# A change to a kernel

A Trainium2 kernel in Tile for eight cores. Each change is traced through the code before it is run; then its result is given, and at the end why.

## The inputs

From the reference program:

~~~python
kernel_name = 'mk_adj_resnorm_d4_adj_r2_918bee'
~~~

The reference program's inputs, by name, type and shape, before any split over the cores:

~~~text
x: bfloat16 [32, 256, 128]
adj: bfloat16 [32, 256, 256]
L0_gnn_W_t: bfloat16 [128, 128]
L0_gnn_b_t: bfloat16 [128]
L0_gnn_W_h: bfloat16 [128, 128]
L0_gnn_theta: bfloat16 [128, 128]
L1_gnn_eps: bfloat16 [1]
L1_gnn_W1: bfloat16 [128, 256]
L1_gnn_b1: bfloat16 [256]
L1_gnn_W2: bfloat16 [256, 128]
L1_gnn_b2: bfloat16 [128]
L2_gnn_w_se: bfloat16 [3, 128]
L2_gnn_b_se: bfloat16 [3]
L2_gnn_conv1_w: bfloat16 [128, 128, 1]
L2_gnn_bn1_g: bfloat16 [128]
L2_gnn_bn1_b: bfloat16 [128]
L2_gnn_bn1_m: bfloat16 [128]
L2_gnn_bn1_v: bfloat16 [128]
L2_gnn_conv2_w: bfloat16 [128, 128, 17]
L2_gnn_bn2_g: bfloat16 [128]
L2_gnn_bn2_b: bfloat16 [128]
L2_gnn_bn2_m: bfloat16 [128]
L2_gnn_bn2_v: bfloat16 [128]
L2_gnn_w_msg: bfloat16 [128, 128]
L2_gnn_b_msg: bfloat16 [128]
L2_gnn_w_ih: bfloat16 [384, 256]
L2_gnn_b_ih: bfloat16 [384]
L2_gnn_w_hh: bfloat16 [384, 128]
L2_gnn_b_hh: bfloat16 [384]
L3_gnn_W_q: bfloat16 [128, 128]
L3_gnn_W_k: bfloat16 [128, 128]
L3_gnn_W_v: bfloat16 [128, 128]
L3_gnn_W_e: bfloat16 [8, 1]
L3_gnn_W_o: bfloat16 [128, 128]
~~~

## The kernel

This version passes the check below.

~~~python
import ml_dtypes
import numpy as np
from concourse import bass, mybir
BF = mybir.dt.bfloat16
F32 = mybir.dt.float32
ACT = mybir.ActivationFunctionType
ALU = mybir.AluOpType
AX = mybir.AxisListType
NBAT = 4
NB = 1
NG = NBAT // NB
W = NB * 256
NBLK = NB * 2
NEG = -1.0e30
def input_shard_spec():
    c = ("core_a", "core_b", "hbm")
    return {"x": (c, None, None), "adj": (c, None, None)}
def _consts():
    bf = ml_dtypes.bfloat16
    eye = np.eye(128, dtype=np.float32)
    C = eye - 1.0 / 128
    J = np.full((128, 128), 1.0 / 128, np.float32)
    I3 = 3.0 * eye
    I2 = np.zeros((128, 2, 64), np.float32)
    for k in range(128):
        I2[k, :, k % 64] = 1.0
    pm = np.zeros((128, 2), np.float32)
    for k in range(128):
        pm[k, (k // 16) % 2] = 1.0
    big = np.concatenate([eye, C, J, I3, I2.reshape(128, 128), pm], axis=1)
    return big.astype(bf)
def kernel(tc, ins, outs):
    nc = tc.nc
    out = outs[0]
    from contextlib import ExitStack
    es = ExitStack()
    with es:
        const = es.enter_context(tc.tile_pool(name="const", bufs=1))
        wk = es.enter_context(tc.tile_pool(name="wk", bufs=4))
        ps = es.enter_context(tc.tile_pool(name="ps", bufs=8, space=bass.MemoryType.PSUM))
        def ct(shape, dt, name):
            return const.tile(shape, dt, name=name, tag=name)
        def psum(name="p", dt=F32):
            n = 512 if dt == F32 else 1024
            return ps.tile([128, n], dt, name=name, tag="p")
        mm = nc.tensor.matmul
        cst = ct([128, 642], BF, "cst")
        cdram = nc.inline_tensor(_consts(), name="cst_table")
        x_sb = ct([128, NBAT, 2, 128], BF, "x_sb")
        adj_sb = ct([128, NBAT, 512], BF, "adj_sb")
        xr = ins["x"][:, :, :].rearrange("b (p q) d -> p b q d", q=2)
        ar = ins["adj"][:, :, :].rearrange("b (p q) m -> p b (q m)", q=2)
        w_h = ct([128, 128], BF, "w_h")
        w_t = ct([128, 128], BF, "w_t")
        theta = ct([128, 128], BF, "theta")
        btc = ct([128, 1], BF, "btc")
        ld = nc.sync.dma_start
        ldA = nc.scalar.dma_start
        ld(out=adj_sb[:, 0:1], in_=ar[:, 0:1])
        ldA(out=cst[:], in_=cdram[:])
        ldA(out=x_sb[:, 0:2], in_=xr[:, 0:2])
        ld(out=w_t[:], in_=ins["L0_gnn_W_t"][:, :])
        ldA(out=theta[:], in_=ins["L0_gnn_theta"][:, :])
        ld(out=adj_sb[:, 1:2], in_=ar[:, 1:2])
        ldA(out=w_h[:], in_=ins["L0_gnn_W_h"][:, :])
        ld(out=x_sb[:, 2:4], in_=xr[:, 2:4])
        ld(out=adj_sb[:, 2:4], in_=ar[:, 2:4])
        nc.gpsimd.dma_start(out=btc[:], in_=ins["L0_gnn_b_t"][:].rearrange("(d o) -> d o", o=1))
        VR = {}
        rows = ct([32, 128], BF, "rows")
        nc.vector.memset(rows[:], 0.0)
        order = [
            ("L1_gnn_b1", 2), ("L1_gnn_b2", 1),
            ("L2_gnn_bn1_g", 1), ("L2_gnn_bn1_b", 1), ("L2_gnn_bn1_m", 1), ("L2_gnn_bn1_v", 1),
            ("L2_gnn_bn2_g", 1), ("L2_gnn_bn2_b", 1), ("L2_gnn_bn2_m", 1), ("L2_gnn_bn2_v", 1),
            ("L2_gnn_b_ih", 3), ("L2_gnn_b_hh", 3),
        ]
        r = 0
        vec_dmas = []
        for nme, k in order:
            VR[nme] = r
            vec_dmas.append((rows[r:r + k, :], ins[nme][:].rearrange("(k d) -> k d", d=128)))
            r += k
        VR["w_se"] = r
        vec_dmas.append((rows[r:r + 3, :], ins["L2_gnn_w_se"][:, :]))
        w1 = ct([128, 256], BF, "w1")
        w2 = ct([128, 2, 128], BF, "w2")
        eps_b = ct([128, 1], BF, "eps_b")
        c1w = ct([128, 128], BF, "c1w")
        c2w = ct([128, 128, 17], BF, "c2w")
        wmsg = ct([128, 128], BF, "wmsg")
        wih = ct([128, 3, 256], BF, "wih")
        whh = ct([128, 3, 128], BF, "whh")
        wq = ct([128, 128], BF, "wq")
        wkk = ct([128, 128], BF, "wkk")
        wv = ct([128, 128], BF, "wv")
        wo = ct([128, 128], BF, "wo")
        we = ct([128, 8], BF, "we")
        bmsg = ct([128, 128], BF, "bmsg")
        nc.vector.memset(bmsg[:], 0.0)
        ld(out=w1[:], in_=ins["L1_gnn_W1"][:, :])
        ld(out=w2[:], in_=ins["L1_gnn_W2"][:, :].rearrange("(k p) d -> p k d", p=128))
        ld(out=c1w[:], in_=ins["L2_gnn_conv1_w"][:, :, :].rearrange("o i k -> o (i k)"))
        ld(out=c2w[:], in_=ins["L2_gnn_conv2_w"][:, :, :])
        for i, (o_, i_) in enumerate(vec_dmas):
            ld(out=o_, in_=i_)
            if i == 2:
                ld(out=eps_b[:], in_=ins["L1_gnn_eps"][:].rearrange("(o k) -> o k", o=1).broadcast_to([128, 1]))
        ld(out=wih[:], in_=ins["L2_gnn_w_ih"][:, :].rearrange("(k p) d -> p k d", p=128))
        ld(out=whh[:], in_=ins["L2_gnn_w_hh"][:, :].rearrange("(k p) d -> p k d", p=128))
        ld(out=wmsg[:], in_=ins["L2_gnn_w_msg"][:, :])
        ld(out=wq[:], in_=ins["L3_gnn_W_q"][:, :])
        ld(out=wkk[:], in_=ins["L3_gnn_W_k"][:, :])
        ld(out=wv[:], in_=ins["L3_gnn_W_v"][:, :])
        ld(out=wo[:], in_=ins["L3_gnn_W_o"][:, :])
        ld(out=we[:], in_=ins["L3_gnn_W_e"][:, :].rearrange("h o -> o h").broadcast_to([128, 8]))
        ld(out=bmsg[0:1, :], in_=ins["L2_gnn_b_msg"][:].rearrange("(o d) -> o d", o=1))
        ident = cst[:, 0:128]
        Cc = cst[:, 128:256]
        Jm = cst[:, 256:384]
        I3 = cst[:, 384:512]
        I2 = cst[:, 512:640]
        pmb = cst[:, 640:642]
        ones = ct([128, 128], BF, "ones")
        nc.vector.memset(ones[:], 1.0)
        h1p = ct([128, NBAT, 272], BF, "h1p")
        nc.vector.memset(h1p[:, :, 0:8], 0.0)
        nc.vector.memset(h1p[:, :, 264:272], 0.0)
        BDv = ct([128, NBAT, 4, 4, 34], BF, "BDv")
        U = ct([128, NBAT * 2, 64], BF, "U")
        def fills(b):
            if b == 0:
                nc.gpsimd.memset(U[:], 0.0)
                nc.gpsimd.memset(U[:, :, 11:13], 1.0)
                nc.gpsimd.memset(U[:, :, 41:43], 1.0)
            nc.gpsimd.memset(BDv[:, b], 0.0)
            nc.gpsimd.memset(BDv[0:64, b, :, :, 16:17], 1.0)
            nc.gpsimd.memset(BDv[64:128, b, :, :, 33:34], 1.0)
        pm = ct([128, 2], F32, "pm")
        nc.vector.tensor_copy(out=pm[:], in_=pmb)
        adjT = ct([128, NBAT, 2, 256], BF, "adjT")
        mskT = ct([128, NBAT, 2, 256], BF, "mskT")
        AM = ct([128, NBAT, 2, 2, 256], BF, "AM")
        xT = ct([128, NBAT * 256], BF, "xT")
        mhalf = ct([128, NBAT * 2], F32, "mhalf")
        nc.vector.memset(mhalf[:], -0.5)
        def rsq(dst, src, eps):
            n = dst.shape[1]
            t = wk.tile([128, n], F32, name="rq", tag="rq")
            nc.vector.tensor_scalar(out=t[:], in0=src, scalar1=eps, scalar2=None, op0=ALU.add)
            nc.gpsimd.tensor_tensor(out=dst, in0=t[:], in1=mhalf[:, 0:n], op=ALU.pow)
        degn = ct([128, NBAT * 2], F32, "degn")
        normn = ct([128, NBAT * 2], F32, "normn")
        xs = ct([128, NBAT * 2, 128], BF, "xs")
        def prep(g):
            b0 = g * NB
            nc.vector.tensor_reduce(
                out=degn[:, b0 * 2:b0 * 2 + NBLK],
                in_=adj_sb[:, b0:b0 + NB].rearrange("p b (q m) -> p (b q) m", q=2),
                axis=AX.X, op=ALU.add)
            rsq(normn[:, b0 * 2:b0 * 2 + NBLK], degn[:, b0 * 2:b0 * 2 + NBLK], 1e-6)
            for b in range(b0, b0 + NB):
                tp = psum("adjt", BF)
                for qm in range(2):
                    for qn in range(2):
                        o = (qm * 2 + qn) * 128
                        nc.tensor.transpose(
                            tp[:, o:o + 128],
                            adj_sb[:, b, qn * 256:(qn + 1) * 256].rearrange("p (m q) -> p q m", q=2)[:, qm, :],
                            ident)
                nc.vector.tensor_copy(out=adjT[:, b].rearrange("p q n -> p (q n)"), in_=tp[:, 0:512])
            tp = psum("xt", BF)
            for k in range(NBLK):
                nc.tensor.transpose(tp[:, k * 128:(k + 1) * 128], x_sb[:, b0 + k // 2, k % 2, :], ident)
            nc.scalar.copy(out=xT[:, b0 * 256:b0 * 256 + W], in_=tp[:, 0:W])
        def prep_mask():
            nc.vector.tensor_scalar(
                out=mskT[:], in0=adjT[:], scalar1=0.0, scalar2=NEG, op0=ALU.is_equal, op1=ALU.mult)
            for h in range(2):
                nc.sync.dma_start(out=AM[0:64, :, :, h, :], in_=adjT[h * 64:(h + 1) * 64])
                nc.sync.dma_start(out=AM[64:128, :, :, h, :], in_=mskT[h * 64:(h + 1) * 64])
        cols = ct([128, 32], F32, "cols")
        hb = ct([128, 8], F32, "hb")
        w_hn = ct([128, 128], BF, "w_hn")
        w2c = ct([128, 2, 128], BF, "w2c")
        I1 = ct([128, 128], BF, "I1")
        b2c = ct([128, 1], F32, "b2c")
        def prep_w0():
            nc.vector.tensor_scalar(out=hb[:, 0:1], in0=btc[:], scalar1=0.5, scalar2=None, op0=ALU.mult)
            nc.vector.tensor_scalar(out=w_hn[:], in0=w_h[:], scalar1=-1.0, scalar2=None, op0=ALU.mult)
        def col(nme, k=0):
            c = VR[nme] + k
            return cols[:, c:c + 1]
        def prep_w1():
            tp = psum("vt", BF)
            nc.tensor.transpose(tp[:, 0:32], rows[:], ident[0:32, 0:32])
            nc.vector.tensor_copy(out=cols[:], in_=tp[:, 0:32])
            sm = wk.tile([128, 2], F32, name="sm", tag="sm")
            nc.vector.tensor_reduce(out=sm[:], in_=w2[:], axis=AX.X, op=ALU.add)
            nc.vector.tensor_scalar(out=sm[:], in0=sm[:], scalar1=1.0 / 128, scalar2=None, op0=ALU.mult)
            for k in range(2):
                nc.vector.tensor_scalar(out=w2c[:, k, :], in0=w2[:, k, :], scalar1=sm[:, k:k + 1], scalar2=None, op0=ALU.subtract)
            e1 = wk.tile([128, 1], F32, name="e1", tag="e1")
            nc.vector.tensor_scalar(out=e1[:], in0=eps_b[:], scalar1=1.0, scalar2=None, op0=ALU.add)
            nc.vector.tensor_scalar(out=I1[:], in0=ident, scalar1=e1[:], scalar2=None, op0=ALU.mult)
            b2b = wk.tile([128, 1], BF, name="b2b", tag="b2b")
            nc.vector.tensor_copy(out=b2b[:], in_=col("L1_gnn_b2"))
            p = psum("b2")
            mm(p[:, 0:1], Cc, b2b[:], start=True, stop=True)
            nc.vector.tensor_copy(out=b2c[:], in_=p[:, 0:1])
        bnv = ct([128, 4], F32, "bnv")
        c1s = ct([128, 128], BF, "c1s")
        c1T = ct([128, 128], BF, "c1T")
        c2T = ct([128, 17, 128], BF, "c2T")
        wmT = ct([128, 128], BF, "wmT")
        wiT = ct([128, 2, 3, 128], BF, "wiT")
        whT = ct([128, 3, 128], BF, "whT")
        seT = ct([128, 3], BF, "seT")
        gb = ct([128, 4], F32, "gb")
        def prep_w2a():
            for i in (1, 2):
                o = (i - 1) * 2
                g_, b_, m_, v_ = (col("L2_gnn_bn%d_%s" % (i, z)) for z in "gbmv")
                rs = wk.tile([128, 1], F32, name="rs", tag="rs")
                rsq(rs[:], v_, 1e-5)
                nc.vector.tensor_tensor(out=bnv[:, o:o + 1], in0=rs[:], in1=g_, op=ALU.mult)
                t = wk.tile([128, 1], F32, name="rt", tag="rt")
                nc.vector.tensor_tensor(out=t[:], in0=m_, in1=bnv[:, o:o + 1], op=ALU.mult)
                nc.vector.tensor_tensor(out=bnv[:, o + 1:o + 2], in0=b_, in1=t[:], op=ALU.subtract)
            nc.vector.tensor_scalar(out=c1s[:], in0=c1w[:], scalar1=bnv[:, 0:1], scalar2=None, op0=ALU.mult)
            nc.vector.tensor_copy(out=seT[:], in_=cols[:, VR["w_se"]:VR["w_se"] + 3])
            bi, bh = VR["L2_gnn_b_ih"], VR["L2_gnn_b_hh"]
            t = wk.tile([128, 2], F32, name="gt", tag="gt")
            nc.vector.tensor_tensor(out=t[:], in0=cols[:, bi:bi + 2], in1=cols[:, bh:bh + 2], op=ALU.add)
            nc.vector.tensor_scalar(out=gb[:, 0:2], in0=t[:], scalar1=0.5, scalar2=None, op0=ALU.mult)
            nc.vector.tensor_copy(out=gb[:, 2:3], in_=cols[:, bi + 2:bi + 3])
            nc.vector.tensor_scalar(out=gb[:, 3:4], in0=cols[:, bh + 2:bh + 3], scalar1=0.5, scalar2=None, op0=ALU.mult)
        def tr_into(srcs, dst_flat, scale=None, eng=None):
            n = len(srcs)
            for s in range(0, n, 8):
                m = min(8, n - s)
                tp = psum("wt", BF)
                for k in range(m):
                    nc.tensor.transpose(tp[:, k * 128:(k + 1) * 128], srcs[s + k], ident)
                dst = dst_flat[:, s * 128:(s + m) * 128]
                if scale is not None:
                    nc.vector.tensor_scalar(out=dst, in0=tp[:, 0:m * 128], scalar1=scale, scalar2=None, op0=ALU.mult)
                else:
                    (eng or nc.vector.tensor_copy)(out=dst, in_=tp[:, 0:m * 128])
        def prep_w2b():
            tr_into([c1w_s[:] for c1w_s in (c1s,)], c1T[:])
            tr_into([wmsg[:]], wmT[:])
            c2f = c2T[:].rearrange("i t o -> i (t o)")
            for lo in range(0, 17, 4):
                hi = min(17, lo + 4)
                tr_into([c2w[:, :, t] for t in range(lo, hi)], c2f[:, lo * 128:hi * 128])
                yield
            for c in range(2):
                tr_into([wih[:, g, c * 128:(c + 1) * 128] for g in range(3)],
                        wiT[:, c].rearrange("i g o -> i (g o)"))
                yield
            tr_into([whh[:, g, :] for g in range(2)], whT[:, 0:2].rearrange("i g o -> i (g o)"))
            tr_into([whh[:, 2, :]], whT[:, 2], scale=0.5)
            yield
        wqT = ct([128, 128], BF, "wqT")
        wkT = ct([128, 128], BF, "wkT")
        wvT = ct([128, 128], BF, "wvT")
        woT = ct([128, 128], BF, "woT")
        WB = ct([128, 4, 128], BF, "WB")
        def prep_w3():
            tr_into([wq[:]], wqT[:], scale=0.25)
            tr_into([wkk[:]], wkT[:])
            tr_into([wv[:]], wvT[:])
            p = psum("wo")
            mm(p[:, 0:128], wo[:], Cc, start=True, stop=True)
            nc.vector.tensor_copy(out=woT[:], in_=p[:, 0:128])
            nc.vector.tensor_tensor(
                out=WB[0:64].rearrange("k g (a j) -> k g a j", a=2),
                in0=I2[0:64].rearrange("k (a j) -> k a j", a=2).unsqueeze(1).broadcast_to([64, 4, 2, 64]),
                in1=we[0:64].rearrange("k (g a) -> k g a", a=2).unsqueeze(3).broadcast_to([64, 4, 2, 64]),
                op=ALU.mult)
            nc.vector.tensor_copy(out=WB[64:128], in_=I2[64:128].unsqueeze(1).broadcast_to([64, 4, 128]))
        def bslice(g):
            return range(g * NB, (g + 1) * NB)
        def lnN(c_ps, dst, nm):
            ss = wk.tile([128, NBLK], F32, name="ss" + nm, tag="ss")
            junk = wk.tile([128, 128], BF, name="jk" + nm, tag="jk")
            for k in range(NBLK):
                nc.scalar.activation(out=junk[:], in_=c_ps[:, k * 128:(k + 1) * 128], func=ACT.Square,
                                     scale=float(128 ** -0.5), accum_out=ss[:, k:k + 1])
            rs = wk.tile([128, NBLK], F32, name="rsn" + nm, tag="rsn")
            rsq(rs[:], ss[:], 1e-5)
            nc.vector.tensor_tensor(
                out=dst, in0=c_ps[:, 0:W].rearrange("p (k d) -> p k d", d=128),
                in1=rs[:].unsqueeze(2).broadcast_to([128, NBLK, 128]), op=ALU.mult)
        st = {}
        def wt(shape, dt, nm):
            return wk.tile(shape, dt, name=nm, tag=nm)
        def rowscale(rs, nm):
            dg = wt([128, NBLK, 128], BF, "dg")
            for k in range(NBLK):
                nc.vector.tensor_scalar(out=dg[:, k, :], in0=ident, scalar1=rs[:, k:k + 1], scalar2=None, op0=ALU.mult)
            rb = psum("rb")
            mm(rb[:, 0:W], ones[:], dg[:].rearrange("p k n -> p (k n)"), start=True, stop=True)
            return rb
        def L0(g):
            b0 = g * NB
            gs = slice(b0 * 256, b0 * 256 + W)
            for k in range(NBLK):
                kk = b0 * 2 + k
                nc.vector.tensor_scalar(
                    out=xs[:, kk, :], in0=x_sb[:, b0 + k // 2, k % 2, :],
                    scalar1=normn[:, kk:kk + 1], scalar2=None, op0=ALU.mult)
            nrm = wt([128, W], F32, "nrm")
            nbp = rowscale(normn[:, b0 * 2:b0 * 2 + NBLK], "n")
            nc.scalar.copy(out=nrm[:], in_=nbp[:, 0:W])
            ap_ = psum("agg")
            for i, b in enumerate(bslice(g)):
                for q in range(2):
                    mm(ap_[:, i * 256:(i + 1) * 256], xs[:, b * 2 + q, :], adjT[:, b, q, :], start=q == 0, stop=q == 1)
            hs = wt([128, W], BF, "hs")
            nc.vector.tensor_tensor(out=hs[:], in0=ap_[:, 0:W], in1=nrm[:], op=ALU.mult)
            yield
            lg = psum("lg")
            mm(lg[:, 0:W], w_t[:], xT[:, gs], start=True, stop=True)
            t = wt([128, W], BF, "t0")
            nc.scalar.activation(out=t[:], in_=lg[:, 0:W], func=ACT.Tanh, scale=0.5, bias=hb[:, 0:1])
            gt = wt([128, W], BF, "g0")
            nc.vector.tensor_scalar(out=gt[:], in0=t[:], scalar1=0.5, scalar2=0.5, op0=ALU.mult, op1=ALU.add)
            yield
            het = psum("het")
            mm(het[:, 0:W], w_h[:], xT[:, gs], start=True, stop=True)
            Q = psum("Q")
            mm(Q[:, 0:W], w_hn[:], xT[:, gs], start=True, stop=False)
            mm(Q[:, 0:W], theta[:], hs[:], start=False, stop=True)
            yield
            u = wt([128, W], BF, "u0")
            nc.vector.tensor_tensor(out=u[:], in0=Q[:, 0:W], in1=gt[:], op=ALU.mult)
            o = wt([128, W], BF, "o0")
            nc.vector.tensor_tensor(out=o[:], in0=het[:, 0:W], in1=u[:], op=ALU.add)
            rl = wt([128, W], BF, "rl")
            nc.scalar.activation(out=rl[:], in_=o[:], func=ACT.Relu, scale=-1.0)
            ex = wt([128, W], BF, "ex")
            nc.scalar.activation(out=ex[:], in_=rl[:], func=ACT.Exp, scale=-1.0)
            xo = wt([128, W], BF, "xo")
            nc.gpsimd.tensor_tensor(out=xo[:], in0=xT[:, gs], in1=o[:], op=ALU.add)
            yield
            c = psum("c0")
            for k in range(NBLK):
                s = slice(k * 128, (k + 1) * 128)
                for j, tt in enumerate((xo, rl, ex)):
                    mm(c[:, s], tt[:, s], Cc, start=j == 0, stop=j == 2)
            x1 = wt([128, NBLK, 128], BF, "x1")
            yield
            lnN(c, x1[:], "0")
            st["x1", g] = x1
            yield
        def lnT(c, x_out, bias, eps, nm):
            sq = wt([128, W], BF, "sq")
            nc.scalar.activation(out=sq[:], in_=c[:, 0:W], func=ACT.Square, bias=bias if bias is not None else 0.0)
            csb = wt([128, W], BF, "csb")
            if bias is None:
                nc.scalar.copy(out=csb[:], in_=c[:, 0:W])
            else:
                nc.scalar.activation(out=csb[:], in_=c[:, 0:W], func=ACT.Identity, bias=bias)
            yield
            vp = psum("var")
            for k in range(NBLK):
                mm(vp[:, k:k + 1], sq[:, k * 128:(k + 1) * 128], Jm[:, 0:1], start=True, stop=True)
            rs = wt([128, NBLK], F32, "rsT")
            rsq(rs[:], vp[:, 0:NBLK], eps)
            yield
            rb = rowscale(rs, nm)
            nc.vector.tensor_tensor(out=x_out, in0=rb[:, 0:W], in1=csb[:], op=ALU.mult)
        def L1(g):
            x1 = st["x1", g]
            hp = psum("h1")
            first = True
            for i, b in enumerate(bslice(g)):
                cs = slice(i * 256, (i + 1) * 256)
                mm(hp[:, cs], x1[:, i * 2, :], adjT[:, b, 0, :], start=first, stop=False, skip_group_check=True)
                first = False
                mm(hp[:, cs], x1[:, i * 2 + 1, :], adjT[:, b, 1, :], start=False, stop=False, skip_group_check=True)
                for q in range(2):
                    k = i * 2 + q
                    mm(hp[:, k * 128:(k + 1) * 128], x1[:, k, :], I1[:], start=False, stop=True, skip_group_check=True)
            hT = wt([128, W], BF, "hT")
            nc.vector.tensor_copy(out=hT[:], in_=hp[:, 0:W])
            yield
            uT = wt([128, 2, W], BF, "uT")
            for k in range(2):
                up = psum("u1")
                mm(up[:, 0:W], w1[:, k * 128:(k + 1) * 128], hT[:], start=True, stop=True)
                if k == 0:
                    nc.scalar.activation(out=uT[:, k, :], in_=up[:, 0:W], func=ACT.Relu, bias=col("L1_gnn_b1", k))
                else:
                    nc.vector.tensor_scalar(out=uT[:, k, :], in0=up[:, 0:W], scalar1=col("L1_gnn_b1", k), scalar2=0.0,
                                            op0=ALU.add, op1=ALU.max)
            yield
            c = psum("c1")
            mm(c[:, 0:W], w2c[:, 0, :], uT[:, 0, :], start=True, stop=False, skip_group_check=True)
            mm(c[:, 0:W], w2c[:, 1, :], uT[:, 1, :], start=False, stop=False, skip_group_check=True)
            for k in range(NBLK):
                mm(c[:, k * 128:(k + 1) * 128], x1[:, k, :], ident, start=False, stop=True, skip_group_check=True)
            x2 = wt([128, W], BF, "x2T")
            yield from lnT(c, x2[:], b2c[:], 1e-5, "1")
            st["x2", g] = x2
            yield
        def L2(g):
            b0 = g * NB
            x2 = st["x2", g]
            p = psum("cv1")
            mm(p[:, 0:W], c1T[:], x2[:], start=True, stop=True)
            nc.scalar.activation(
                out=h1p[:, b0:b0 + NB, 8:264].rearrange("c b (p q) -> c b q p", q=2),
                in_=p[:, 0:W].rearrange("c (b q p) -> c b q p", b=NB, q=2),
                func=ACT.Relu, bias=bnv[:, 1:2])
            k0 = b0 * 2
            sp = psum("s")
            for k in range(NBLK):
                mm(sp[:, k * 3:k * 3 + 3], x2[:, k * 128:(k + 1) * 128], seT[:], start=True, stop=True)
            yield
            S = wt([128, NBLK, 3], F32, "S")
            nc.vector.tensor_copy(out=S[:], in_=sp[:, 0:NBLK * 3].rearrange("p (k c) -> p k c", c=3))
            Ug = U[:, k0:k0 + NBLK, :]
            nc.vector.tensor_copy(
                out=Ug[:, :, 32:44].rearrange("p k (r c) -> p k r c", c=6)[:, :, :, 0:3],
                in_=S[:].unsqueeze(2).broadcast_to([128, NBLK, 2, 3]))
            nc.vector.tensor_tensor(out=Ug[:, :, 35:38], in0=S[:], in1=Ug[:, :, 32:35], op=ALU.subtract)
            nc.vector.tensor_scalar(out=Ug[:, :, 0:3], in0=Ug[:, :, 32:35], scalar1=2.0, scalar2=None, op0=ALU.mult)
            nc.vector.tensor_scalar(out=Ug[:, :, 3:9], in0=Ug[:, :, 32:38],
                                    scalar1=2.0, scalar2=None, op0=ALU.mult)
            SQ = wt([128, NBLK, 3], F32, "SQ")
            nc.vector.tensor_tensor(out=SQ[:], in0=S[:], in1=S[:], op=ALU.mult)
            qn = wt([128, NBLK], F32, "qn")
            nc.vector.tensor_reduce(out=qn[:], in_=SQ[:], axis=AX.X, op=ALU.add, negate=True)
            nc.vector.tensor_copy(out=Ug[:, :, 9:10], in_=qn[:].unsqueeze(2))
            nc.vector.tensor_tensor(out=Ug[:, :, 10:11], in0=qn[:].unsqueeze(2), in1=Ug[:, :, 9:10], op=ALU.subtract)
            nc.vector.tensor_copy(out=Ug[:, :, 43:45], in_=Ug[:, :, 9:11])
            yield
            tp = psum("ut", BF)
            for k in range(NBLK):
                nc.tensor.transpose(tp[0:64, k * 128:(k + 1) * 128], Ug[:, k, :], ident)
            LT = wt([16, W], BF, "LT")
            RT = wt([16, W], BF, "RT")
            nc.vector.tensor_copy(out=LT[:], in_=tp[0:16, 0:W])
            nc.vector.tensor_copy(out=RT[:], in_=tp[32:48, 0:W])
            yield
            A = wt([128, NB, 2, 256], BF, "A")
            for i in range(NB):
                dp = psum("dist")
                for q in range(2):
                    k = i * 2 + q
                    mm(dp[:, q * 256:(q + 1) * 256], LT[:, k * 128:(k + 1) * 128], RT[:, i * 256:(i + 1) * 256],
                       start=True, stop=True)
                nc.scalar.activation(out=A[:, i].rearrange("p q n -> p (q n)"), in_=dp[:, 0:512], func=ACT.Exp)
                nc.vector.tensor_tensor(out=A[:, i], in0=A[:, i], in1=adjT[:, b0 + i], op=ALU.mult)
            yield
            mp = psum("msg")
            for k in range(NBLK):
                s = slice(k * 128, (k + 1) * 128)
                mm(mp[:, s], x2[:, s], wmT[:], start=True, stop=False)
                mm(mp[:, s], ones[:], bmsg[:], start=False, stop=True)
            msg = wt([128, NBLK, 128], BF, "msg")
            nc.vector.tensor_scalar(out=msg[:].rearrange("p k d -> p (k d)"), in0=mp[:, 0:W], scalar1=0.0, scalar2=None, op0=ALU.max)
            yield
            p = psum("cv2")
            for t in range(17):
                mm(p[:, 0:W], c2T[:, t, :], h1p[:, b0:b0 + NB, t:t + 256], start=t == 0, stop=t == 16)
            xc0 = wt([128, W], BF, "xc0")
            if True:
                for i in range(NB):
                    cs = slice(i * 256, (i + 1) * 256)
                    nc.vector.scalar_tensor_tensor(
                        out=xc0[:, cs].rearrange("c (q p) -> c q p", q=2),
                        in0=p[:, cs].rearrange("c (p q) -> c q p", q=2),
                        scalar=bnv[:, 2:3], in1=x2[:, cs].rearrange("c (q p) -> c q p", q=2),
                        op0=ALU.mult, op1=ALU.add)
            xc = wt([128, W], BF, "xc")
            nc.vector.tensor_scalar(out=xc[:], in0=xc0[:], scalar1=bnv[:, 3:4], scalar2=0.0, op0=ALU.add, op1=ALU.max)
            yield
            np_ = psum("nmp")
            for i in range(NB):
                for q in range(2):
                    mm(np_[:, i * 256:(i + 1) * 256], msg[:, i * 2 + q, :], A[:, i, q, :], start=q == 0, stop=q == 1)
            xn = wt([128, W], BF, "xn")
            nc.vector.tensor_copy(out=xn[:], in_=np_[:, 0:W])
            def gate(gi, with_h, with_i):
                p = psum("g%d" % gi)
                terms = []
                if with_h:
                    terms.append((whT[:, gi, :], x2))
                if with_i:
                    terms += [(wiT[:, 0, gi, :], xc), (wiT[:, 1, gi, :], xn)]
                for j, (w_, x_) in enumerate(terms):
                    mm(p[:, 0:W], w_, x_[:], start=j == 0, stop=j == len(terms) - 1)
                return p
            yield
            pr = gate(0, True, True)
            tr = wt([128, W], BF, "tr")
            nc.scalar.activation(out=tr[:], in_=pr[:, 0:W], func=ACT.Tanh, scale=0.5, bias=gb[:, 0:1])
            tr1 = wt([128, W], BF, "tr1")
            nc.vector.tensor_scalar(out=tr1[:], in0=tr[:], scalar1=1.0, scalar2=None, op0=ALU.add)
            yield
            ph = gate(2, True, False)
            v = wt([128, W], F32, "vv")
            nc.vector.scalar_tensor_tensor(out=v[:], in0=ph[:, 0:W], scalar=gb[:, 3:4], in1=tr1[:], op0=ALU.add, op1=ALU.mult)
            yield
            pn = gate(2, False, True)
            w_ = wt([128, W], F32, "ww")
            nc.vector.tensor_tensor(out=w_[:], in0=pn[:, 0:W], in1=v[:], op=ALU.add)
            nn = wt([128, W], BF, "nn")
            nc.scalar.activation(out=nn[:], in_=w_[:], func=ACT.Tanh, bias=gb[:, 2:3])
            yield
            pz = gate(1, True, True)
            tz = wt([128, W], BF, "tz")
            nc.scalar.activation(out=tz[:], in_=pz[:, 0:W], func=ACT.Tanh, scale=0.5, bias=gb[:, 1:2])
            d = wt([128, W], BF, "dd")
            nc.vector.tensor_tensor(out=d[:], in0=x2[:], in1=nn[:], op=ALU.subtract)
            e = wt([128, W], BF, "ee")
            nc.vector.tensor_tensor(out=e[:], in0=tz[:], in1=d[:], op=ALU.mult)
            pp = wt([128, W], BF, "pp")
            nc.vector.tensor_tensor(out=pp[:], in0=nn[:], in1=e[:], op=ALU.add)
            yield
            c = psum("c2")
            mm(c[:, 0:W], Cc, pp[:], start=True, stop=False)
            mm(c[:, 0:W], I3, x2[:], start=False, stop=True)
            x3 = wt([128, W], BF, "x3T")
            yield from lnT(c, x3[:], None, 4e-5, "2")
            st["x3", g] = x3
            yield
        def L3(g):
            b0 = g * NB
            x3 = st["x3", g]
            qp = psum("q")
            mm(qp[:, 0:W], wqT[:], x3[:], start=True, stop=True)
            qT = wt([128, W], BF, "qT")
            nc.vector.tensor_copy(out=qT[:], in_=qp[:, 0:W])
            yield
            kp = psum("k")
            mm(kp[:, 0:W], wkT[:], x3[:], start=True, stop=True)
            BDk = wt([128, NB * 4, 2, 64], BF, "BDk")
            for a in range(2):
                nc.vector.tensor_scalar(
                    out=BDk[:, :, a, :], in0=kp[:, 0:W].rearrange("p (k j) -> p k j", j=64),
                    scalar1=pm[:, a:a + 1], scalar2=None, op0=ALU.mult)
            yield
            vp = psum("v")
            for k in range(NBLK):
                s = slice(k * 128, (k + 1) * 128)
                mm(vp[:, s], x3[:, s], wvT[:], start=True, stop=True)
            for h in range(2):
                for a in range(2):
                    nc.vector.tensor_copy(
                        out=BDv[a * 64:(a + 1) * 64, b0:b0 + NB, :, :, a * 17:a * 17 + 16]
                        .rearrange("p b (q h) g d -> p h (b q) g d", h=2)[:, h],
                        in_=vp[h * 64:(h + 1) * 64, 0:W].rearrange("p (k g a d) -> p a k g d", a=2, g=4, d=16)[:, a])
            yield
            Ob = wt([128, NBLK, 128], BF, "Ob")
            for i, b in enumerate(bslice(g)):
                op_ = psum("o")
                first = True
                pend = None
                def pv(u):
                    nonlocal first
                    PT, qj = u
                    for gx in range(4):
                        for qi in range(2):
                            for h in range(2):
                                mm(op_[:, (qi * 4 + gx) * 34:(qi * 4 + gx) * 34 + 34],
                                   PT[:, gx, h, qi * 128:(qi + 1) * 128],
                                   BDv[:, b, qj * 2 + h, gx, :],
                                   start=first, stop=(qj == 1 and h == 1), skip_group_check=True)
                                first = False
                for qj in range(2):
                    S = [psum("S%d" % gx) for gx in range(4)]
                    for gx in range(4):
                        mm(S[gx][:], WB[:, gx, :], AM[:, b, qj].rearrange("p h n -> p (h n)"),
                           start=True, stop=False, skip_group_check=True)
                    for h in range(2):
                        for gx in range(4):
                            ks = slice(gx * 32, gx * 32 + 32)
                            mm(S[gx][:, h * 256:(h + 1) * 256],
                               BDk[ks, i * 4 + qj * 2 + h].rearrange("p a j -> p (a j)"),
                               qT[ks, i * 256:(i + 1) * 256],
                               start=False, stop=True, skip_group_check=True, tile_position=(gx * 32, 0))
                    PT = wt([128, 4, 2, 256], BF, "PT")
                    for gx in range(4):
                        nc.scalar.activation(out=PT[:, gx].rearrange("p h n -> p (h n)"), in_=S[gx][:], func=ACT.Exp)
                    yield
                    if pend is not None:
                        pv(pend)
                        yield
                    pend = (PT, qj)
                yield
                pv(pend)
                yield
                ov = op_[:, 0:272].rearrange("p (a d) -> p a d", d=17)
                rc = wt([128, 16, 1], F32, "rc")
                nc.vector.reciprocal(out=rc[:], in_=ov[:, :, 16:17])
                nc.vector.tensor_tensor(
                    out=Ob[:, i * 2:(i + 1) * 2, :].rearrange("p q (h d) -> p (q h) d", d=16),
                    in0=ov[:, :, 0:16], in1=rc[:].broadcast_to([128, 16, 16]), op=ALU.mult)
            yield
            tp = psum("ot", BF)
            for k in range(NBLK):
                nc.tensor.transpose(tp[:, k * 128:(k + 1) * 128], Ob[:, k, :], ident)
            OT = wt([128, W], BF, "OT")
            nc.vector.tensor_copy(out=OT[:], in_=tp[:, 0:W])
            yield
            c = psum("c3")
            for k in range(NBLK):
                s = slice(k * 128, (k + 1) * 128)
                mm(c[:, s], OT[:, s], woT[:], start=True, stop=False)
                mm(c[:, s], x3[:, s], ident, start=False, stop=True)
            yield
            lnN(c, y_sb[:, b0 * 2:b0 * 2 + NBLK, :], "3")
            yield
        y_sb = ct([128, NBAT * 2, 128], BF, "y_sb")
        every = [ct([128, 8, NBLK * 128], BF, "every%d" % g) for g in range(NG)]
        def send(g):
            b0 = g * NB
            ksl = slice(b0 * 2, b0 * 2 + NBLK)
            with tc.collective(replica_groups=[list(range(8))], shared_outs=[every[g][:]], sems=1) as cc:
                (recv,) = cc.sems
                inc = cc.remote_dma_broadcast_einops(
                    every[g][:],
                    y_sb[:, ksl, :].rearrange("p k d -> p (k d)"), remote_sem=recv, repeat="R p f -> S p R f")
                cc.wait_inc(recv, inc, acquire=[every[g][:]])
            orr = out[:, :, :].rearrange("(r b) (p q) d -> p r b (q d)", b=NBAT, q=2)
            for b in range(b0, b0 + NB):
                nc.sync.dma_start(out=orr[:, :, b, :],
                                  in_=every[g][:, :, (b - b0) * 256:(b - b0 + 1) * 256])
        def thread(g):
            prep(g)
            yield
            if g == 0:
                prep_w0()
            yield from L0(g)
            fills(g)
            yield from L1(g)
            yield from L2(g)
            yield from L3(g)
            send(g)
        def weights():
            prep_w1()
            yield
            prep_w2a()
            yield
            prep_mask()
            yield
            yield from prep_w2b()
            prep_w3()
        ths = [thread(g) for g in range(NG)]
        wth = weights()
        SKEW = 2
        WSTART = 9
        REGION = 9
        E = mybir.EngineType
        live = list(range(NG))
        def rounds(lo, hi):
            for n in range(lo, hi):
                for g in list(live):
                    if n >= g * SKEW:
                        try:
                            next(ths[g])
                        except StopIteration:
                            live.remove(g)
                if n >= WSTART:
                    next(wth, None)
        with tc.manual_schedule(engines={E.PE, E.DVE, E.Activation, E.Pool}):
            rounds(0, 6)
            next(wth)
            rounds(6, REGION)
        rounds(REGION, 200)
~~~

## The check

Each version is built for the chip and then run in the instruction-level simulator with its race detector on. The run must end, and the outputs must be finite and agree with the reference within bounds. A version can fail by a data race, a semaphore race, a deadlock, NaN or inf, wrong values, a read of memory that it has not written, or a refusal by the build. The simulator fills memory that was never written with NaN and refuses most reads of bytes that still belong to an earlier tile. Tile gives a tile its slot at its first write; tiles of one tag take their slots in the order in which the code first writes them, while other ready work may be reordered; a deadlock over slots is found when the kernel is built.

## Change 1, to the kernel above

~~~diff
--- before.py
+++ after.py
@@ -149,16 +149,10 @@
             t = wk.tile([128, n], F32, name="rq", tag="rq")
             nc.vector.tensor_scalar(out=t[:], in0=src, scalar1=eps, scalar2=None, op0=ALU.add)
             nc.gpsimd.tensor_tensor(out=dst, in0=t[:], in1=mhalf[:, 0:n], op=ALU.pow)
-        degn = ct([128, NBAT * 2], F32, "degn")
         normn = ct([128, NBAT * 2], F32, "normn")
         xs = ct([128, NBAT * 2, 128], BF, "xs")
         def prep(g):
             b0 = g * NB
-            nc.vector.tensor_reduce(
-                out=degn[:, b0 * 2:b0 * 2 + NBLK],
-                in_=adj_sb[:, b0:b0 + NB].rearrange("p b (q m) -> p (b q) m", q=2),
-                axis=AX.X, op=ALU.add)
-            rsq(normn[:, b0 * 2:b0 * 2 + NBLK], degn[:, b0 * 2:b0 * 2 + NBLK], 1e-6)
             for b in range(b0, b0 + NB):
                 tp = psum("adjt", BF)
                 for qm in range(2):
@@ -173,6 +167,14 @@
             for k in range(NBLK):
                 nc.tensor.transpose(tp[:, k * 128:(k + 1) * 128], x_sb[:, b0 + k // 2, k % 2, :], ident)
             nc.scalar.copy(out=xT[:, b0 * 256:b0 * 256 + W], in_=tp[:, 0:W])
+            yield
+            dp = psum("deg")
+            for k in range(NBLK):
+                for q in range(2):
+                    mm(dp[:, k:k + 1], adjT[:, b0 + k // 2, q, (k % 2) * 128:(k % 2 + 1) * 128], ones[:, 0:1],
+                       start=q == 0, stop=q == 1)
+            rsq(normn[:, b0 * 2:b0 * 2 + NBLK], dp[:, 0:NBLK], 1e-6)
+            yield
         def prep_mask():
             nc.vector.tensor_scalar(
                 out=mskT[:], in0=adjT[:], scalar1=0.0, scalar2=NEG, op0=ALU.is_equal, op1=ALU.mult)
@@ -632,8 +634,7 @@
                 nc.sync.dma_start(out=orr[:, :, b, :],
                                   in_=every[g][:, :, (b - b0) * 256:(b - b0 + 1) * 256])
         def thread(g):
-            prep(g)
-            yield
+            yield from prep(g)
             if g == 0:
                 prep_w0()
             yield from L0(g)
@@ -653,23 +654,22 @@
             prep_w3()
         ths = [thread(g) for g in range(NG)]
         wth = weights()
-        SKEW = 2
-        WSTART = 9
+        E = mybir.EngineType
+        JOINT = 17
+        LAG = 7
+        WSTART = 6
+        ev = []
+        for g in range(NG):
+            for k in range(120):
+                ev.append((k + (0 if k < JOINT else LAG * (g // 2)), g))
+        for k in range(20):
+            ev.append((WSTART + k, 9))
+        ev.sort()
+        def run(lo, hi):
+            for t, g in ev:
+                if lo <= t < hi:
+                    next(wth if g == 9 else ths[g], None)
         REGION = 9
-        E = mybir.EngineType
-        live = list(range(NG))
-        def rounds(lo, hi):
-            for n in range(lo, hi):
-                for g in list(live):
-                    if n >= g * SKEW:
-                        try:
-                            next(ths[g])
-                        except StopIteration:
-                            live.remove(g)
-                if n >= WSTART:
-                    next(wth, None)
         with tc.manual_schedule(engines={E.PE, E.DVE, E.Activation, E.Pool}):
-            rounds(0, 6)
-            next(wth)
-            rounds(6, REGION)
-        rounds(REGION, 200)
+            run(0, REGION)
+        run(REGION, 1000)
~~~

### Trace

1. The diff, hunk by hunk.
 - Hunk 1 drops `degn`, its `tensor_reduce` and the `rsq` on it.
 - Hunk 2 makes `prep` a generator: a yield after the `xT` copy, then a PSUM tile `deg` (tag "p", F32) filled by `mm` from `adjT` and `ones[:, 0:1]`, then `rsq` into `normn`, then a yield.
 - Hunk 3 replaces `prep(g)` and a yield by `yield from prep(g)`.
 - Hunk 4 replaces `rounds` by a sorted event list: `JOINT = 17`, `LAG = 7`, `WSTART = 6`, weights as index 9. Pool tags and `bufs` stay.

2. Degree matmul, operands. The transposes put `adj[2p+qn, 2j+qm]` at partition j, column `(qm*2+qn)*128+p`, so `adjT[j, b, qm, qn*128+p]`. The new lhsT is `adjT[:, b0 + k // 2, q, (k % 2)*128 : ...]`. With NB = 1, k is qn and q is qm. The output `dp[p, k]` is the sum over both q of adj[2p+k, 2j+q], the whole row. The removed reduce gave the row sum for node 2p+q in column b·2+q, so the index matches `normn[:, b0*2 + k]`. Both operands are bf16 in SBUF and the output is fp32.

3. Do the two groups in one bank damage each other? Trip k=0: q=0 start, q=1 stop, column 0. Trip k=1: q=0 start clears the bank's bits, not its data, as the Trainium skill's PSUM page states. Column 0's group is already finished, so its sum stays. `rsq` then reads `dp[:, 0:2]`, both columns written. The VectorE read of fp32 PSUM is legal; GpSimd receives only `t` and `mhalf`, both in SBUF.

4. Who writes the inputs first? `ones` is memset before the threads run. `adjT[:, b]` is written in step 0 of the same thread, and `normn` in step 1. L0 reads it in step 2.

5. Step numbers per thread.
 - 0 prep, 1 deg, 2 aggregate, 3 lg, 4 het and Q, 5 u/o/xo, 6 c0, 7 lnN.
 - 8 fills and h1, 9 u1, 10 c1, 11 var, 12 rb and x2.
 - 13 cv1 and s, 14 U, 15 ut, 16 dist, 17 msg, 18 cv2, 19 nmp, 20 to 23 gates, 24 c2, 25 var, 26 x3.
 - 27 q, 28 k, 29 v, 30 PT0, 31 PT1, 32 pv, 33 empty, 34 pv, 35 Ob, 36 ot, 37 c3, 38 lnN, 39 send.
 All four threads run step k at t=k up to 16; threads 2 and 3 run step 17 at t=24. 120 events per thread cover 40 steps; `next(..., None)` absorbs the rest.

6. Is a weight consumed before the code that writes it?
 - Weights: t=6 `prep_w1`, 7 `prep_w2a`, 8 `prep_mask`, 9 to 13 the c2 chunks (c1T and wmT in the first), 14 and 15 wih, 16 whh, 17 `prep_w3`. The 20 events suffice.
 - Consumers: `I1` at t=8, `cols` at 9, `w2c` and `b2c` at 10, `c1T`, `bnv`, `seT` at 13, `wmT` at 17, `c2T` at 18, `wiT`/`whT` at 20, `wqT` at 27, `WB`/`AM` at 30. Each comes later than its writer.
 - `prep_mask` at t=8 reads all of `adjT`, written at t=0 for every batch.
 - `hb` and `w_hn` come from thread 0's step 2 at t=2; the other threads read them at t=3 and 4. `U` is zeroed in thread 0 at t=8 and written from t=14. Every order holds.

7. PSUM slots: 8, one bank each. Which tiles cross a yield?
 - het and Q (4 to 5), c0 (6 to 7), sp (13 to 14), `op_` (32 to 35), c3 (37 to 38).
 - First trip of pressure, t=4: het0, Q0, ..., het3, Q3 take exactly 8. Could the last wait for ever? The lg tiles were released by tanh at t=3, earlier on the in-order engines, and no weight event exists before t=6. At t=5 thread 0 reads het0 and Q0 and takes no new PSUM tile, so all eight drain. Exactly full, but no ninth tile is needed.
 - t=6: four c0 tiles stay, plus vt and then b2, each consumed at once: at most 6. t=7 needs no PSUM tile for lnN. t=8: h1 tiles are copied out in their step.
 - t=13: sp holds up to 4, cv1 and wt are transient.
 - t=30: threads 0 and 1 each take four S tiles while threads 2 and 3 at step 23 take a pz consumed in its step.
 - t=32: two `op_` beside transient var tiles.
 - t=37: two c3 held, then thread 2 takes four S (6), and thread 3 waits for thread 2's Exp, which depends on no later tile. No cycle appears.

8. SBUF slots in `wk`, 4 per tag. Four lockstep threads need at most one live tile per thread and tag: `hs`, `g0`, `rl`, `ex`, `xo`, `x1`, `sq`, `csb`, `rsT`, `x2T`, `A` each reach 4. `PT` is the exception: two per thread, since PT1 is written at step 31 before PT0 is read at 32. Would four threads need 8? Threads 0 and 1 hold four from t=31 to 32 and two until 34; threads 2 and 3 write their first at t=37. The LAG of 7 closes it. `x3T` of threads 0 and 1 (26 to 37) and of 2 and 3 (from 33) makes 4.

9. In-order region, t below 9. In `lnN` VectorE's multiply waits for Pool's pow, whose input is the VectorE add just before. The deg step has the same chain: PE, DVE, Pool, with L0's DVE reads later. The DMA loads precede the region and wait on nothing in it. The `AM` copies at t=8 are on SP and wait for `adjT` and `mskT`. Nothing points backwards.

10. Send. Threads 0 and 1 send at t=39, 2 and 3 at t=46, still in order 0 to 3, each with its own `every[g]` and its own semaphore from its own `tc.collective`. The printed lines give no shared receive buffer.

11. Weighing. The riskiest new access is the eight-bank peak of het and Q at t=4. It is closed by the fact that step 5 consumes both tiles without needing another bank and the weights begin only at t=6; the second is `PT`, closed by LAG. Degrees keep the same index and fp32 sum. The forecast is a pass, with a small remainder for the collectives and builder behaviour that are not printed.

Verdict before the run: it passes the check (chance of passing: 88 in 100).

### Result

The version passed the check.

## Why change 1 passed

A near version read memory that it had not written, or went out of bounds:

~~~text
concourse.bass_interp.WorkerFailure: Worker process crashed during simulation: 1 (exit code 1), 2 (exit code 1), 3 (exit code 1), 4 (exit code 1), 5 (exit code 1), 6 (exit code 1), 7 (exit code 1), 8 (exit code 1)
Worker 1 raised RuntimeError: Attempt to read data for sbuf tensor I1_185 (id: 44) accessed memory that's uninitialized
(The other workers' errors are in this exception's `raised`, and on stderr.)
~~~

From that version to this one:

~~~diff
--- before.py
+++ after.py
@@ -658,5 +658,5 @@
         JOINT = 17
         LAG = 7
-        WSTART = 8
+        WSTART = 6
         ev = []
         for g in range(NG):
~~~

The place most easily broken is the start of the weight stream against the threads that consume it. `ev` is sorted by time, then index, and weights carry index 9, so at equal t they are traced after every thread. `I1` is written only in `prep_w1`, the first weight event, at t = `WSTART`. It is first read in `L1`, `mm(hp[:, k * 128:(k + 1) * 128], x1[:, k, :], I1[:], ...)`. Counting yields (two in `prep`, six in `L0`), that is step 8 of each thread, and all four threads run it at t=8.

With `WSTART = 8`, thread 0's matmul at t=8 is traced before the `prep_w1` event of the same t. No earlier write of `I1` exists for Tile to depend on, so the read comes first: the near run's message names `I1_185` as uninitialized. `WSTART = 6` puts `prep_w1` at t=6, two rounds ahead. The one differing line and the named tensor pin this. The deciding rule comes from the code's sort order and the message: a tile must be written earlier in traced order than its first read.

On a chip. No chip run of this version is shown, and a pass in the simulator leaves that open.

The trace in hindsight. Step 6 decided it: weights at t=6, `I1` read at t=8, every other consumer after its writer. Its t values recount correctly, including `prep_w3` at 17.

Step 8 holds: of the tags that the threads write, only `PT` has two live tiles per thread. It leaves out the weight stream, where `prep_w2a` writes "rq", "rs" and "rt" twice in one step, each consumed in that step. The PT count of four holds, so the conclusion stands.

Step 10 leaned on the unprinted semaphore handling of `tc.collective`. The pass settles the slot doubts of steps 7 and 8 for the build.

To carry over. When a change moves a preparation stream's start in a hand-ordered event list, compare, for each prepared tile, the event that writes it with the first event that reads it, including the tie order at equal times.
